# Edge tiles padded per source block to pairs instead of groups of four, with per-pair node sums, offsets and PSUM banks

A Trainium2 kernel in raw Bass, reviewed for correctness before it was run.

## The reference

~~~python
import numpy as np
import jax
import jax.numpy as jnp
def _softmax(x, axis=-1):
    return jax.nn.softmax(x, axis=axis)
def _gelu(x):
    return jax.nn.gelu(x, approximate=True)
def _silu(x):
    return jax.nn.silu(x)
def _sigmoid(x):
    return jax.nn.sigmoid(x)
def _layernorm(x, axis=-1, eps=1e-05):
    m = jnp.mean(x, axis=axis, keepdims=True)
    v = jnp.var(x, axis=axis, keepdims=True)
    return (x - m) / jnp.sqrt(v + eps)
def _scatter_add(tgt, idx, src, axis=0):
    return tgt.at[idx].add(src)
def _segment_sum(src, seg, n):
    return jax.ops.segment_sum(src, seg, n)
kernel_name = 'mk_gnn_preln_d2_gnn_r8_896af3'
def setup_inputs(seed: int=0):
    np.random.seed(seed)
    _w = jnp.asarray
    def _rec_inputs():
        import jax
        import jax.numpy as jnp
        _gk = jax.random.key(seed)
        x = -8.776e-05 + 1 * jax.random.normal(jax.random.fold_in(_gk, 1), (1250, 512), jnp.float32)
        _s = jax.random.randint(jax.random.fold_in(_gk, 2), (20000,), 0, 1250, jnp.int32)
        _d = jax.random.randint(jax.random.fold_in(_gk, 3), (20000,), 0, 1250, jnp.int32)
        _loop = jnp.arange(1250, dtype=jnp.int32)
        src = jnp.concatenate([_s, _d, _loop])
        dst = jnp.concatenate([_d, _s, _loop])
        _o = jnp.argsort(dst, stable=True)
        src = src[_o]
        dst = dst[_o]
        edge_weight = jax.random.uniform(jax.random.fold_in(_gk, 13), (41250,), jnp.float32, 0.0, 0.999998)
        return (x, src, dst, edge_weight)
    x, src, dst, edge_weight = _rec_inputs()
    def _L0_gnn_setup():
        import jax, jax.numpy as jnp
        import numpy as np
        N_NODES = 1250
        N_EDGES = 20000
        D_FEAT = 512
        OUT_CH = 512
        key = jax.random.key(seed)
        k1, k2, k3, k4 = jax.random.split(key, 4)
        x = jax.random.normal(k1, (N_NODES, D_FEAT), dtype=jnp.float32)
        edge_index = jax.random.randint(k2, (N_EDGES, 2), 0, N_NODES, dtype=jnp.int64)
        W = jax.random.normal(k3, (OUT_CH, 2 * D_FEAT), dtype=jnp.float32) / np.sqrt(2 * D_FEAT)
        b = jax.random.normal(k4, (OUT_CH,), dtype=jnp.float32) * 0.01
        return {'x': x, 'edge_index': edge_index, 'num_local_nodes': N_NODES, 'W': W, 'b': b}
    _L0_gnn_all = _L0_gnn_setup()
    _L0_gnn_in = {k: v for k, v in _L0_gnn_all.items() if k in ('W', 'b')}
    del _L0_gnn_all
    def _L1_gnn_setup():
        import jax, jax.numpy as jnp
        import numpy as np
        N_NODES = 12500
        N_EDGES = 50000
        IN_FT = 512
        OUT_FT = 512
        key = jax.random.key(seed)
        k_feat, k_ei, k_ew, k_w, k_a = jax.random.split(key, 5)
        feat = jax.random.normal(k_feat, (N_NODES, IN_FT), dtype=jnp.float32)
        edge_index = jax.random.randint(k_ei, (2, N_EDGES), 0, N_NODES, dtype=jnp.int64)
        edge_weight = jax.random.uniform(k_ew, (N_EDGES,), dtype=jnp.float32)
        bound = float(np.sqrt(6.0 / (IN_FT + OUT_FT)))
        W = jax.random.uniform(k_w, (OUT_FT, IN_FT), dtype=jnp.float32, minval=-bound, maxval=bound)
        alpha = jnp.array(0.25, dtype=jnp.float32)
        return {'feat': feat, 'edge_index': edge_index, 'edge_weight': edge_weight, 'num_nodes': N_NODES, 'W': W, 'alpha': alpha}
    _L1_gnn_all = _L1_gnn_setup()
    _L1_gnn_in = {k: v for k, v in _L1_gnn_all.items() if k in ('W', 'alpha')}
    del _L1_gnn_all
    return {'x': x, 'src': src, 'dst': dst, 'edge_weight': edge_weight, 'L0_gnn_W': _L0_gnn_in['W'], 'L0_gnn_b': _L0_gnn_in['b'], 'L1_gnn_W': _L1_gnn_in['W'], 'L1_gnn_alpha': _L1_gnn_in['alpha']}
def reference(x, src, dst, edge_weight, L0_gnn_W, L0_gnn_b, L1_gnn_W, L1_gnn_alpha):
    import jax
    import jax.numpy as jnp
    def _L0_gnn_ref(x, edge_index, num_local_nodes, W, b):
        import jax, jax.numpy as jnp
        import numpy as np
        N_NODES = 1250
        N_EDGES = 20000
        D_FEAT = 512
        OUT_CH = 512
        src = edge_index[:, 0]
        tgt = edge_index[:, 1]
        x_i = x[src]
        x_j = x[tgt]
        x_ij = jnp.concatenate([x_i, x_j], axis=1)
        m_ij = jax.nn.relu(x_ij @ W.T + b)
        out = jax.ops.segment_sum(m_ij, src, num_segments=num_local_nodes)
        return out
    def _L1_gnn_ref(feat, edge_index, edge_weight, num_nodes, W, alpha):
        import jax, jax.numpy as jnp
        import numpy as np
        N_NODES = 12500
        N_EDGES = 50000
        IN_FT = 512
        OUT_FT = 512
        h = jnp.einsum('ni,oi->no', feat, W)
        row, col = (edge_index[0], edge_index[1])
        msgs = h[row] * edge_weight[:, None]
        out = jax.ops.segment_sum(msgs, col, num_segments=num_nodes)
        return jnp.where(out >= 0, out, alpha * out)
    edge_index = jnp.stack([src, dst])
    edge_index_t = jnp.stack([src, dst], axis=1)
    h = jnp.maximum(_layernorm(x, axis=-1), 0.0)
    x = x + _L0_gnn_ref(h, edge_index_t, 1250, L0_gnn_W, L0_gnn_b)
    h = jnp.maximum(_layernorm(x, axis=-1), 0.0)
    x = x + _L1_gnn_ref(h, edge_index, edge_weight, 1250, L1_gnn_W, L1_gnn_alpha)
    return x
_drawn_inputs = setup_inputs
def setup_inputs(seed=0):
    import zlib
    import numpy as np
    out = dict(_drawn_inputs(seed))
    spreads = {}
    factors = {'L0_gnn_b': 3.811}
    for name, (base, spread) in spreads.items():
        noise = np.random.default_rng([zlib.crc32(name.encode()), seed]).standard_normal(out[name].shape)
        drawn = base * np.exp(spread * noise) if base else spread * noise
        out[name] = jnp.asarray(drawn.astype(out[name].dtype))
    for name, factor in factors.items():
        out[name] = (out[name] * factor).astype(out[name].dtype)
    return out
~~~

## The kernel before

This version passed the check below.

Parts that the change does not touch are left out, as marked.

~~~python
from contextlib import ExitStack
import concourse.bass as bass
from concourse import mybir
ALU = mybir.AluOpType
ACT = mybir.ActivationFunctionType
AX = mybir.AxisListType
F32 = mybir.dt.float32
F32R = mybir.dt.float32r
BF16 = mybir.dt.bfloat16
F16 = mybir.dt.float16
I32 = mybir.dt.int32
P = 128
N = 1250
D = 512
E = 41250
BN = 125
NBLK = N // BN
NBKT = NBLK * NBLK
EROWS = 125
ECOLS = E // EROWS
TILE = 128
GRP = 4
MAXT = (E + (TILE - 1) * NBKT) // TILE + NBLK * (GRP - 1)
NGRP = MAXT // GRP
NT = NGRP * GRP
FIELDS = 2
COUNT_COLS = 15
NCOUNT = ECOLS // COUNT_COLS
CCOL = 15
DMA_COLS = 10
PE_COLS = CCOL - DMA_COLS
PIECES = 5
RING = 5
NEXT = 3
NCHUNK = ECOLS // CCOL
UNROLL = 6
KC = D // P
OHW = BN + 1
MAGIC = 12582912.0
EPS = 1e-5
IN_RANGE = "the offsets come from counts of started blocks and buckets, 1 to 10 or 100 by construction"
assert EROWS * ECOLS == E and NCOUNT * COUNT_COLS == ECOLS and NCHUNK * CCOL == ECOLS and NCHUNK % 2 == 0 and (NGRP - 4) % UNROLL == 0
def build(nc, x, src, dst, edge_weight, w0, b0, w1, alpha, out):
    table_dram = nc.dram_tensor("edge_table", [P * NT, FIELDS], F32).ap()
    with ExitStack() as top:
        def sb(name, shape, dt, scope=top, side="left"):
            return scope.enter_context(nc.sbuf_tensor(name, shape, dt, side=side))
        def sem(name):
            return top.enter_context(nc.semaphore(name))
        S = sb("S", [P, NBLK, D], F32)
        ident = sb("ident", [P, P], F32)
        iota = sb("iota", [P, NT], F32)
        local_s = sb("local_s", [P, NT], F32)
        local_d = sb("local_d", [P, NT], F32)
        weight_h = sb("weight_h", [P, NT], F32R)
        weight_l = sb("weight_l", [P, NT], F32)
        expand_at = sb("expand_at", [1, NGRP, 2 * GRP], I32)
        gather_at = sb("gather_at", [1, NGRP, 2 * GRP], I32)
        ident_b = sb("ident_b", [P, P], BF16)
        alpha_t = sb("alpha_t", [P, 1], F32)
# ... lines 61 to 70 left out
        with ExitStack() as scope:
# ... lines 72 to 117 left out
            psum = scope.enter_context(nc.psum_tensor("psum1", [P, 8, 512], F32))
# ... lines 119 to 165 left out
            with nc.Block() as block:
# ... lines 167 to 185 left out
                def _(pool):
                    pool.iota(iota[:], [[1, NT]], base=0, channel_multiplier=0,
                              allow_small_or_imprecise_dtypes=True).then_inc(consts, 1)
                    pool.memset(raw[:], 0.0).then_inc(cleared, 1)
                    pool.memset(ones[:], 1.0).then_inc(pool_own, 1)
# ... lines 191 to 195 left out
                    pool.iota(bkt_small[:, 0:1], [[0, 1]], base=0, channel_multiplier=1,
                              allow_small_or_imprecise_dtypes=True).then_inc(consts, 1)
                    pool.iota(minus_no[:], [[0, 1]], base=-1, channel_multiplier=-1,
                              allow_small_or_imprecise_dtypes=True).then_inc(consts, 1)
                    pool.wait_ge(cleared_dram, 16)
                    with pool.Fori(0, NCHUNK // 2) as it:
                        for k in range(2):
# ... lines 203 to 205 left out
                            for c in range(DMA_COLS):
                                pool.indirect_dma_start(
                                    table_dram[:, :], bass.IndirectOffsetOnAxis(ap=stage_row[k][:, c:c + 1], axis=0),
                                    stage_pay[k][:, c, :], None).then_inc(scattered[k], 16)
                @block.vector
                def _(dve):
# ... lines 212 to 216 left out
                    dve.memset(eps_t[:], EPS).then_inc(dconst, 1)
                    dve.memset(ones_row[:], 1.0).then_inc(dconst, 1)
                    dve.wait_ge(edges_in, 32)
                    own(dve.tensor_copy(node_f[:, 0, :], src_i[:]))
# ... lines 221 to 227 left out
                    for c in range(NCOUNT):
# ... lines 229 to 231 left out
                        dve.tensor_tensor(onehot[c % 2][:],
                                          bucket[:, c * COUNT_COLS:(c + 1) * COUNT_COLS].unsqueeze(2).to_broadcast(shape),
                                          iota[0:EROWS, 0:NBKT].unsqueeze(1).to_broadcast(shape), ALU.is_equal).then_inc(hot_ready, 1)
                    for k in range(2):
                        own(dve.scalar_tensor_tensor(out=blk_b[:, k, :], in0=blk_a[:, k, :], scalar=-float(BN),
                                                     in1=node_f[:, k, :], op0=ALU.mult, op1=ALU.add))
                    own(dve.tensor_scalar(pieces[:, :, 0], blk_b[:, 0, :], 1.0, None, ALU.add))
                    own(dve.tensor_scalar(pieces[:, :, 1], blk_b[:, 1, :], 1.0, float(TILE), ALU.add, ALU.mult))
                    own(dve.tensor_tensor(payload[:, :, 0], pieces[:, :, 0], pieces[:, :, 1], ALU.add))
                    dve.wait_ge(weight_in, 16)
                    own(dve.tensor_copy(payload[:, :, 1], weight[:]))
                    left = weight[:]
                    for k in range(2, PIECES):
                        own(dve.tensor_copy(pieces[:, :, k], left))
                        if k < PIECES - 1:
                            own(dve.tensor_tensor(blk_b[:, k % 2, :], left, pieces[:, :, k], ALU.subtract))
                            left = blk_b[:, k % 2, :]
                    own(dve.tensor_copy(iota_h[:], iota[0:EROWS, :]))
                    dve.wait_ge(counted, 1)
                    dve.tensor_copy(row_count[:], count_ps).then_inc(count_out, 1)
                    dve.wait_ge(totals, 1)
                    own(dve.tensor_scalar(zt[:], total_ps, (TILE - 1) / 2, 1.0 / TILE, ALU.add, ALU.mult))
                    own(dve.tensor_scalar(tiles_to[:], zt[:], MAGIC, None, ALU.add))
                    own(dve.tensor_scalar(tiles_of[:], tiles_to[:], -MAGIC, None, ALU.add))
                    in_blk, grp_a, grp_b, grp_to, start = (blk_small[:, k, :] for k in range(5))
                    own(dve.tensor_reduce(in_blk, tiles_of.rearrange("p (s d) -> p s d", s=NBLK), AX.X, ALU.add))
                    own(dve.tensor_scalar(grp_a, in_blk, (GRP - 1) / 2, 1.0 / GRP, ALU.add, ALU.mult))
                    own(dve.tensor_scalar(grp_b, grp_a, MAGIC, None, ALU.add))
                    own(dve.tensor_scalar(grp_a, grp_b, -MAGIC, None, ALU.add))
                    own(dve.tensor_tensor_scan(grp_to, ones_row[:, 0:NBLK], grp_a, 0.0, ALU.mult, ALU.add))
                    own(dve.tensor_tensor(grp_b, grp_to, grp_a, ALU.subtract))
                    own(dve.tensor_tensor_scan(tiles_to[:], ones_row[:], tiles_of[:], 0.0, ALU.mult, ALU.add))
                    own(dve.tensor_tensor(zt[:], tiles_to[:], tiles_of[:], ALU.subtract))
                    first_of_blk = zt.rearrange("p (s d) -> p s d", s=NBLK)[:, :, 0]
                    own(dve.scalar_tensor_tensor(out=start, in0=grp_b, scalar=float(GRP), in1=first_of_blk,
                                                 op0=ALU.mult, op1=ALU.subtract))
                    own(dve.tensor_tensor(tile_base.rearrange("p (s d) -> p s d", s=NBLK),
                                          zt.rearrange("p (s d) -> p s d", s=NBLK),
                                          start.unsqueeze(2).to_broadcast([EROWS, NBLK, NBLK]), ALU.add))
                    dve.scalar_tensor_tensor(out=slot_next[0][:], in0=tile_base[:], scalar=float(TILE), in1=above_ps,
                                             op0=ALU.mult, op1=ALU.add).then_inc(slot_step, 1)
                    dve.wait_ge(std_ready, 1)
                    dve.reciprocal(rstd[0:BN, :], sums[:, 2, :]).then_inc(rstd_ready, 1)
                    dve.wait_ge(rstd_ready, 1)
                    dve.tensor_tensor(shift[0:BN, :], neg_mean[0:BN, :], rstd[0:BN, :], ALU.mult).then_inc(rstd_ready, 1)
                    def hot_column(m, k, i, first):
                        r = (k * PE_COLS + i) % RING
                        if not first:
                            dve.wait_ge(placed, m * PE_COLS + (i + 1 - RING))
                        c = DMA_COLS + i
                        dve.tensor_scalar(hot_tile[r][:], iota_h[:], tile_no[k][:, c:c + 1], None, ALU.is_equal)
                        dve.tensor_scalar(hot_lane[r][:], iota_h[:, 0:TILE], lane[k][:, c:c + 1], None,
                                          ALU.is_equal).then_inc(col_hot, 1)
                    def slots_of_chunk(it, k, first=False, behind=True):
                        m = it * 2 + k
                        for c in range(CCOL):
                            n = it * (2 * CCOL) + (k * CCOL + c)
                            col = bucket[:, c + k * CCOL:c + k * CCOL + 1] if first else bucket[:, bass.ds(n, 1)]
                            now, then = slot_next[c % NEXT], slot_next[(c + 1) % NEXT]
                            dve.wait_ge(slot_step, 1 if first and k + c == 0 else n * 2)
                            dve.scalar_tensor_tensor(out=then[:], in0=iota[0:EROWS, 0:NBKT], scalar=col, in1=now[:],
                                                     op0=ALU.is_equal, op1=ALU.add).then_inc(slot_step, 1)
# ... lines 294 to 306 left out
                        if not (first and k == 0):
                            dve.wait_ge(staged, m * 2)
                        dve.tensor_scalar(whole, slot[k][:], -(TILE - 1) / 2, 1.0 / TILE, ALU.add, ALU.mult).then_inc(slot_math, 1)
                        dve.wait_ge(slot_math, m * 4 + 1)
                        dve.tensor_scalar(shifted, whole, MAGIC, None, ALU.add).then_inc(slot_math, 1)
                        dve.wait_ge(slot_math, m * 4 + 2)
                        dve.tensor_scalar(tile_no[k][:], shifted, -MAGIC, None, ALU.add).then_inc(slot_math, 1)
                        dve.wait_ge(slot_math, m * 4 + 3)
                        dve.scalar_tensor_tensor(out=lane[k][:], in0=tile_no[k][:], scalar=-float(TILE), in1=slot[k][:],
                                                 op0=ALU.mult, op1=ALU.add).then_inc(slot_math, 1)
                        cols = payload[:, k * CCOL:k * CCOL + DMA_COLS, :] if first else \
                            payload[:, bass.ds(m * CCOL, DMA_COLS), :]
                        dve.tensor_copy(stage_pay[k][:], cols).then_inc(staged, 1)
                        dve.wait_ge(slot_math, m * 4 + 4)
                        dve.scalar_tensor_tensor(out=stage_row[k][:], in0=lane[k][:, 0:DMA_COLS], scalar=float(NT),
                                                 in1=tile_no[k][:, 0:DMA_COLS], op0=ALU.mult, op1=ALU.add).then_inc(staged, 1)
                        cols = pieces[:, k * CCOL + DMA_COLS:(k + 1) * CCOL, :] if first else \
                            pieces[:, bass.ds(m * CCOL + DMA_COLS, PE_COLS), :]
# ... lines 325 to 331 left out
                    for i in range(PE_COLS):
                        hot_column(NCHUNK - 1, 1, i, False)
                    dve.wait_ge(consts, 4)
                    dve.wait_ge(base_col, 1)
                    n_bkt, t1, t2, t3, src_start, col_base, dst_coef, all_one = (bkt_small[:, i:i + 1] for i in range(8))
                    own(dve.tensor_copy(col_base, base_col_ps))
                    own(dve.tensor_scalar(started[:], iota[0:NBKT, :], col_base, None, ALU.is_ge))
                    own(dve.tensor_scalar(t1, n_bkt, -(NBLK - 1) / 2, 1.0 / NBLK, ALU.add, ALU.mult))
                    own(dve.tensor_scalar(t2, t1, MAGIC, None, ALU.add))
                    own(dve.tensor_scalar(t3, t2, -MAGIC, -float(NBLK), ALU.add, ALU.mult))
                    own(dve.tensor_tensor(t1, n_bkt, t3, ALU.add))
                    own(dve.tensor_scalar(src_start, t1, 0.0, None, ALU.is_equal))
                    own(dve.tensor_scalar(dst_coef, src_start, -float(NBLK), 1.0, ALU.mult, ALU.add))
                    dve.memset(all_one, 1.0).then_inc(started_ready, 1)
                    dve.wait_ge(tables_ps, 1)
                    own(dve.tensor_scalar(expand_at[:, :, 0:GRP], psum[0:1, 1, 0:NT].rearrange("p (g j) -> p g j", j=GRP),
                                          float(NBLK - 1), float(D), ALU.add, ALU.mult))
                    own(dve.tensor_scalar(gather_at[:, :, 0:GRP], psum[0:1, 7, 0:NT].rearrange("p (g j) -> p g j", j=GRP),
                                          -1.0, float(BN), ALU.add, ALU.mult))
                    for at in (expand_at, gather_at):
                        own(dve.tensor_scalar(at[:, :, GRP], psum[0:1, 6, 0:NGRP], -1.0, float(D), ALU.add, ALU.mult))
                    dve.wait_ge(placed, NCHUNK * PE_COLS)
                    dve.wait_ge(table_in, 16)
                    own(dve.tensor_tensor(code, code, code_ps, ALU.add))
                    own(dve.tensor_tensor(weight_all, weight_all, weight_ps, ALU.add))
                    own(dve.tensor_scalar(local_s[:], code, -(TILE - 2) / 2, 1.0 / TILE, ALU.add, ALU.mult))
                    own(dve.tensor_scalar(weight_l[:], local_s[:], MAGIC, None, ALU.add))
                    own(dve.tensor_scalar(local_d[:], weight_l[:], -MAGIC, None, ALU.add))
                    own(dve.scalar_tensor_tensor(out=local_s[:], in0=local_d[:], scalar=-float(TILE), in1=code,
                                                 op0=ALU.mult, op1=ALU.add))
                    own(dve.tensor_copy(weight_h[:], weight_all))
                    own(dve.tensor_tensor(weight_l[:], weight_all, weight_h[:].bitcast(F32), ALU.subtract))
                @block.tensor
                def _(pe):
                    pe.wait_ge(ab_out, 1)
                    for c in range(NCOUNT):
                        pe.wait_ge(hot_ready, c + 1)
                        for k in range(COUNT_COLS):
                            mm = pe.matmul(count_ps, ident_b[0:EROWS, 0:EROWS], onehot[c % 2][:, k, :],
                                           start=(c == 0 and k == 0), stop=(c == NCOUNT - 1 and k == COUNT_COLS - 1))
                        mm.then_inc(counted if c == NCOUNT - 1 else hot_used, 1)
                    pe.wait_ge(count_out, 1)
                    pe.wait_ge(consts, 3)
                    pe.matmul(total_ps, ones[0:EROWS, 0:EROWS], row_count[:], start=True, stop=True)
                    pe.matmul(above_ps, before[0:EROWS, 0:EROWS], row_count[:], start=True, stop=True).then_inc(totals, 1)
                    pe.wait_ge(w_loaded, 16)
                    for i in range(2 * KC):
# ... lines 379 to 383 left out
                    pe.wait_ge(small_in, 32)
                    def place(it, cols, first=False):
                        for i in cols:
                            pe.wait_ge(pieces_ready, it * (2 * PE_COLS) + i + 1)
# ... lines 388 to 402 left out
                    with pe.Fori(1, NCHUNK // 2) as it:
# ... lines 404 to 406 left out
                        for c in range(KC):
                            mm = pe.transpose(psum[:, 4, c * BN:(c + 1) * BN], h1[:, c * P:(c + 1) * P], ident[0:BN, 0:BN])
                        mm.then_inc(tr_ready, 1)
                        place(it, range(0, 2))
# ... lines 411 to 413 left out
                        product(b, 1)
                        place(it, range(4, 6))
                        for m in range(2):
                            pe.wait_ge(ab_hi_out, b * 2 + m + 1)
                            pe.matmul(psum[0:BN, 6 + m, :], minus_ident[0:BN, 0:BN],
                                      (a_hi, b_hi)[m][:, bass.ds(b * D, D)], start=False, stop=True,
                                      skip_group_check=True).then_inc(ab_low, 1)
                        place(it, range(6, 10))
                    pe.matmul(base_col_ps, tile_base[0:1, :], ones[0:1, 0:1], start=True, stop=True).then_inc(base_col, 1)
                    pe.wait_ge(started_ready, 1)
                    pe.wait_ge(ab_out, 2 * NBLK + 1)
                    pe.matmul(psum[0:1, 1, 0:NT], bkt_small[:, 6:7], started[:], start=True, stop=True)
                    pe.matmul(psum[0:1, 6, 0:NGRP], bkt_small[:, 4:5], started[:, 0:NT:GRP], start=True, stop=True)
                    pe.matmul(psum[0:1, 7, 0:NT], bkt_small[:, 7:8], started[:], start=True, stop=True).then_inc(tables_ps, 1)
                @block.scalar
                def _(act):
                    act.wait_ge(consts, 3)
                    act.copy(ident_b[:], ident[:]).then_inc(ab_out, 1)
                    act.mul(minus_ident[:], ident[:], -1.0).then_inc(act_own, 1)
                    act.wait_ge(x_in, 16)
                    steps = 1
                    for b in range(NBLK):
                        act.wait_ge(act_own, steps)
                        act.activation(h1[:], S[0:BN, b, :], ACT.Identity, accum_out=sums[:, 0, b:b + 1]).then_inc(act_own, 1)
                        steps += 1
                    act.wait_ge(act_own, steps)
                    act.mul(neg_mean[0:BN, :], sums[:, 0, :], -1.0 / D).then_inc(act_own, 1)
                    steps += 1
                    for b in range(NBLK):
                        act.wait_ge(act_own, steps)
                        act.activation(h1[:], S[0:BN, b, :], ACT.Square, bias=neg_mean[0:BN, b:b + 1],
                                       accum_out=sums[:, 1, b:b + 1]).then_inc(act_own, 1)
                        steps += 1
                    act.wait_ge(act_own, steps)
# ... lines 448 to 450 left out
                    for i in range(2 * KC):
                        act.wait_ge(tr_ready, i + 1)
                        act.copy(w0T[:, i, :], psum[:, 4 + i % 2, :]).then_inc(tr_out, 1)
                    act.wait_ge(rstd_ready, 2)
                    def pieces_of(it, cols):
# ... lines 456 to 461 left out
                    def out_of_psum(b, m, part, done):
                        cols = bass.ds(b * D, D)
                        act.copy((a_hi, b_hi, a_lo, b_lo)[2 * part + m][:, cols], psum[0:BN, 6 + m, :]).then_inc(done, 1)
                    pieces_of(0, range(2 * PE_COLS))
                    with act.Fori(1, NCHUNK // 2) as it:
                        b = it - 1
                        act.wait_ge(tr_ready, b + 2 * KC)
                        act.activation(h1[:], S.rearrange("p b d -> p (b d)")[0:BN, bass.ds(b * D, D)], ACT.Relu,
                                       bias=shift[0:BN, bass.ds(b, 1)], scale=rstd[0:BN, bass.ds(b, 1)]).then_inc(h_ready, 1)
                        pieces_of(it, range(0, 2))
                        act.wait_ge(tr_ready, b + 2 * KC + 1)
                        act.copy(h1T[:], psum[:, 4, 0:KC * BN].rearrange("p (c n) -> p c n", c=KC)).then_inc(tr_out, 1)
                        pieces_of(it, range(2, 4))
                        act.wait_ge(ab_ps, b * 2 + 1)
# ... lines 476 to 485 left out
        M = sb("M", [BN, NBKT, BN], F32, scope)
# ... lines 487 to 497 left out
        edge_ps = [psum_scope.enter_context(nc.psum_tensor(f"edge_ps{k}", [P, D], F32)) for k in range(GRP)]
        spread_ps = psum_scope.enter_context(nc.psum_tensor("spread_ps", [BN, GRP * P], F32))
        node_ps = [psum_scope.enter_context(nc.psum_tensor(f"node_ps{k}", [BN, D], F32)) for k in range(2)]
        m_ps = psum_scope.enter_context(nc.psum_tensor("m_ps", [BN, GRP, P], F32))
# ... lines 502 to 516 left out
        with nc.Block() as block:
            @block.gpsimd
            def _(pool):
                def group(g, k, first=False):
                    pool.wait_ge(hots_d, g + 1)
                    if not first:
                        pool.wait_ge(m_ready, g)
                    for f, part in enumerate((weight_h[:].bitcast(F32), weight_l)):
                        pool.tensor_tensor(hot_w[:, f], hot_d[k][:],
                                           part[:, bass.ds(g * GRP, GRP)].unsqueeze(2).to_broadcast([P, GRP, OHW]),
                                           ALU.mult).then_inc(hots_w, 1)
                group(0, 0, first=True)
                pool.memset(M[:], 0.0).then_inc(m_clear, 1)
                group(1, 1)
                with pool.Fori(1, NGRP // 2) as it:
                    group(it * 2, 0)
                    group(it * 2 + 1, 1)
            @block.tensor
            def _(pe):
                def spread(row, g):
                    pe.matmul(spread_ps[:], ident_b[0:NGRP, bass.ds(g, 1)].to_broadcast([NGRP, BN]), row[:],
                              start=True, stop=True).then_inc(spread_ready, 1)
                def sum_tile(g, j, k):
                    pe.wait_ge(lo_ready, g * GRP + j + 1)
                    pe.matmul(node_ps[k][:], hot_s[k][:, j, 0:BN], msg_hi[j][:], start=(j == 0), stop=False)
                    pe.matmul(node_ps[k][:], hot_s[k][:, j, 0:BN], msg_lo[j][:], start=False,
                              stop=(j == GRP - 1)).then_inc(tile_summed, 1)
                def weights(g, k):
                    pe.wait_ge(hots_w, g * 2 + 2)
                    for j in range(GRP):
                        for f in range(2):
                            mm = pe.matmul(m_ps[:, j, 0:OHW], hot_s[k][:, j, 0:BN], hot_w[:, f, j, :],
                                           start=(f == 0), stop=(f == 1))
                    mm.then_inc(m_ready, 1)
                def offsets(g):
                    _, at = nc.values_load_multi_w_load_instructions(
                        expand_at[0:1, bass.ds(g, 1), 0:GRP + 1].rearrange("p g j -> p (g j)"),
                        engines=[mybir.EngineType.PE], min_val=0, max_val=(NBLK - 1) * D,
                        skip_runtime_bounds_check_because=IN_RANGE)
                    return at
                def group(g, k, at, first=False, last=False, load_next=False):
                    a_rows = bass.ds(at[GRP], D)
                    at_next = None
                    for j in range(GRP):
                        b_rows = bass.ds(at[j], D)
                        ts, td = turned_s[k][:, j * P:(j + 1) * P], turned_d[k][:, j * P:(j + 1) * P]
                        if j == 0:
                            pe.wait_ge(turned, g * 2 + 1)
                        pe.matmul(edge_ps[j][:], td, b_hi[:, b_rows], start=True, stop=False)
                        pe.matmul(edge_ps[j][:], td, b_lo[:, b_rows], start=False, stop=False)
                        if j == 0:
                            pe.wait_ge(turned, g * 2 + 2)
                        pe.matmul(edge_ps[j][:], ts, a_hi[:, a_rows], start=False, stop=False)
                        pe.matmul(edge_ps[j][:], ts, a_lo[:, a_rows], start=False, stop=True).then_inc(edge_ready, 1)
                        if j == 0 and not last:
                            pe.wait_ge(squared, g * 2 + 2)
                            spread(row_d, g + 1)
                        if j == 1 and not last:
                            pe.wait_ge(squared, g * 2 + 3)
                            spread(row_s, g + 1)
                        if j >= 2:
                            sum_tile(g, j - 2, k)
                        elif not first:
                            sum_tile(g - 1, j + 2, 1 - k)
                        if j == 1 and not first:
                            weights(g - 1, 1 - k)
                        if j == 1 and load_next:
                            at_next = offsets(g + 1)
                    return at_next
# ... lines 586 to 606 left out
            def _(act):
# ... lines 608 to 610 left out
                def one_hot_of(n, hot):
                    act.wait_ge(squared, n)
                    act.activation(hot[:], square[:], ACT.Relu, bias=1.0, scale=-1.0).then_inc(turned, 1)
                def group(g, k, last=False):
                    for j in range(GRP):
                        act.wait_ge(edge_ready, g * GRP + j + 1)
                        act.activation(msg_hi[j][:], edge_ps[j][:], ACT.Relu).then_inc(hi_ready, 1)
                        if not last:
                            if j == 0:
# ... lines 620 to 625 left out
                            if j == 2:
                                one_hot_of(g * 2 + 4, turned_s[1 - k])
                for f, row in enumerate((row_d, row_s)):
                    act.wait_ge(rows_ps, f + 1)
                    act.copy(row[:], edge_ps[f][0:NGRP, :]).then_inc(rows_out, 1)
                square_of(1)
                one_hot_of(1, turned_d[0])
                act.wait_ge(turned, 1)
                square_of(2)
                one_hot_of(2, turned_s[0])
                group(0, 0)
                group(1, 1)
                with act.Fori(0, (NGRP - 4) // UNROLL) as it:
                    for i in range(UNROLL):
                        group(it * UNROLL + 2 + i, i % 2)
                group(NGRP - 2, 0)
                group(NGRP - 1, 1, last=True)
            @block.vector
            def _(dve):
                def offsets(g):
                    _, at = nc.values_load_multi_w_load_instructions(
                        gather_at[0:1, bass.ds(g, 1), 0:GRP + 1].rearrange("p g j -> p (g j)"),
                        engines=[mybir.EngineType.DVE], min_val=0, max_val=(NBKT - 1) * BN,
                        skip_runtime_bounds_check_because=IN_RANGE)
                    return at
                def add_sums(g, k, at, first=False):
                    dve.wait_ge(tile_summed, g * GRP + GRP)
                    if not first:
                        dve.wait_ge(node_added, g)
                    row = nc.s_assert_within(at[GRP], 0, (NBLK - 1) * D, skip_runtime_bounds_check_because=IN_RANGE)
                    rows = S.rearrange("p b d -> p (b d)")[0:BN, bass.ds(row, D)]
                    dve.tensor_tensor(rows, rows, node_ps[k][:], ALU.add).then_inc(node_added, 1)
                def add_weights(g, at, first=False):
                    flat = M.rearrange("p b n -> p (b n)")
                    dve.wait_ge(m_ready, g + 1)
                    for j in range(GRP):
                        if first and j == 0:
                            dve.wait_ge(m_clear, 1)
                        else:
                            dve.wait_ge(m_added, g * GRP + j)
                        part = flat[:, bass.ds(at[j], BN)]
                        dve.tensor_tensor(part, part, m_ps[:, j, 0:BN], ALU.add).then_inc(m_added, 1)
                def make_hots(hot, local, g):
                    return dve.tensor_tensor(hot[:], iota[:, 1:1 + OHW].unsqueeze(1).to_broadcast([P, GRP, OHW]),
                                             local[:, bass.ds(g * GRP, GRP)].unsqueeze(2).to_broadcast([P, GRP, OHW]),
                                             ALU.is_equal)
                def group(g, k, before, first=False, second=False, last=False):
                    for j in range(GRP):
                        dve.wait_ge(hi_ready, g * GRP + j + 1)
                        dve.scalar_tensor_tensor(out=msg_lo[j][:], in0=edge_ps[j][:], scalar=0.0,
                                                 in1=msg_hi[j][:].bitcast(F32), op0=ALU.max,
                                                 op1=ALU.subtract).then_inc(lo_ready, 1)
                        if j == 0 and not last:
                            if not first:
                                dve.wait_ge(hots_w, g * 2)
                            make_hots(hot_d[1 - k], local_d, g + 1).then_inc(hots_d, 1)
                        if j == 1:
                            if not last:
                                if not first:
                                    dve.wait_ge(m_ready, g)
                                make_hots(hot_s[1 - k], local_s, g + 1)
                            if not first:
                                add_sums(g - 1, 1 - k, before, first=second)
                        if j == 2 and not first:
                            add_weights(g - 1, before, first=second)
                make_hots(hot_d[0], local_d, 0).then_inc(hots_d, 1)
                make_hots(hot_s[0], local_s, 0)
                group(0, 0, None, first=True)
                group(1, 1, offsets(0), second=True)
                with dve.Fori(0, (NGRP - 4) // UNROLL) as it:
                    for i in range(UNROLL):
                        group(it * UNROLL + 2 + i, i % 2, offsets(it * UNROLL + 1 + i))
                group(NGRP - 2, 0, offsets(NGRP - 3))
                group(NGRP - 1, 1, offsets(NGRP - 2), last=True)
                at = offsets(NGRP - 1)
                add_weights(NGRP - 1, at)
                add_sums(NGRP - 1, 1, at)
        psum_scope.close()
        scope_ab.close()
        with ExitStack() as tail:
            def sb3(name, shape, dt):
                return sb(name, shape, dt, tail, "right")
            G = sb3("G", [BN, NBLK, D], F32)
            w1_in = sb3("w1_in", [P, KC, D], F32)
            w1T = sb3("w1T", [P, KC, D], F32)
            h2 = [sb3(f"h2_{k}", [BN, D], F32) for k in range(2)]
            h2T = [sb3(f"h2T{k}", [P, KC, BN], F32) for k in range(2)]
            result = [sb3(f"result{k}", [BN, D], F32) for k in range(2)]
            neg_part = sb3("neg_part", [BN, D], F32)
# ... lines 715 to 717 left out
            psum = tail.enter_context(nc.psum_tensor("psum3", [P, 8, 512], F32))
# ... lines 719 to 732 left out
            with nc.Block() as block:
# ... lines 734 to 742 left out
                def _(dve):
# ... lines 744 to 752 left out
                    dve.scalar_tensor_tensor(out=shift[0:BN, :], in0=mv[:, :, 0], scalar=-1.0, in1=rstd[0:BN, :],
                                             op0=ALU.mult, op1=ALU.mult).then_inc(rstd3, 1)
                    for b in range(NBLK):
                        o = psum[0:BN, 4 + b % 4, :]
# ... lines 757 to 760 left out
                        if b >= 1:
                            dve.wait_ge(out_ready, b)
                        dve.tensor_scalar(neg_part[:], o, 0.0, alpha_t[0:BN, :], ALU.min, ALU.mult).then_inc(out_step, 1)
                        dve.wait_ge(out_step, 2 * b + 1)
                        dve.scalar_tensor_tensor(out=res[:], in0=o, scalar=0.0, in1=neg_part[:], op0=ALU.max,
# ... lines 766 to 769 left out
                def _(act):
                    act.wait_ge(var_ready, NBLK)
                    act.activation(std[:], mv[:, :, 1], ACT.Sqrt, bias=eps_t[0:BN, :]).then_inc(std3, 1)
                    for i in range(KC):
                        act.wait_ge(tr3, i + 1)
                        act.copy(w1T[:, i, :], psum[:, i % 2, :]).then_inc(tr3_out, 1)
                    act.wait_ge(rstd3, 2)
                    for b in range(NBLK):
# ... lines 778 to 781 left out
                        if b >= 1:
                            act.wait_ge(g_ps, b)
                            act.copy(G[:, b - 1, :], psum[0:BN, 2 + (b - 1) % 2, :]).then_inc(g_out, 1)
                        act.wait_ge(tr3, KC + b + 1)
                        act.copy(h2T[b % 2][:], psum[:, b % 2, 0:KC * BN].rearrange("p (c n) -> p c n", c=KC)).then_inc(tr3_out, 1)
                    act.wait_ge(g_ps, NBLK)
                    act.copy(G[:, NBLK - 1, :], psum[0:BN, 2 + (NBLK - 1) % 2, :]).then_inc(g_out, 1)
                @block.tensor
                def _(pe):
# ... lines 791 to 825 left out
_INS = ['x', 'src', 'dst', 'edge_weight', 'L0_gnn_W', 'L0_gnn_b', 'L1_gnn_W', 'L1_gnn_alpha']
def kernel(**inputs):
# ... lines 828 to 833 left out
    for name in _INS:
        a = _np.ascontiguousarray(inputs[name])
        arrays[f"in_{name}_dram"] = a
        args.append(nc.dram_tensor(f"in_{name}_dram", a.shape, _mybir.dt.from_np(a.dtype), kind="ExternalInput").ap())
    out = nc.dram_tensor("out_dram", (N, D), F32, kind="ExternalOutput").ap()
# ... lines 839 to 842 left out
~~~

## The change

Each source block's edge tiles were rounded up to a multiple of four so that one group of four shared one source block. Rounding to pairs lowers the worst-case tile count from 451 to 431 and the group count from 112 to 108. Each group now carries two source-block offsets, one per pair. The two `node_ps` banks hold the two pairs of a group instead of alternating by group, and the Vector engine adds each bank to its own rows of `S`.

~~~diff
--- before.py
+++ after.py
@@ -19,10 +19,11 @@
 EROWS = 125
 ECOLS = E // EROWS
 TILE = 128
 GRP = 4
-MAXT = (E + (TILE - 1) * NBKT) // TILE + NBLK * (GRP - 1)
-NGRP = MAXT // GRP
+PAIR = 2
+MAXT = (E + (TILE - 1) * NBKT) // TILE + NBLK * (PAIR - 1)
+NGRP = -(-MAXT // GRP)
 NT = NGRP * GRP
 FIELDS = 2
 COUNT_COLS = 15
 NCOUNT = ECOLS // COUNT_COLS
@@ -32,9 +33,9 @@
 PIECES = 5
 RING = 5
 NEXT = 3
 NCHUNK = ECOLS // CCOL
-UNROLL = 6
+UNROLL = 4
 KC = D // P
 OHW = BN + 1
 MAGIC = 12582912.0
 EPS = 1e-5
@@ -252,19 +253,19 @@
                     dve.wait_ge(totals, 1)
                     own(dve.tensor_scalar(zt[:], total_ps, (TILE - 1) / 2, 1.0 / TILE, ALU.add, ALU.mult))
                     own(dve.tensor_scalar(tiles_to[:], zt[:], MAGIC, None, ALU.add))
                     own(dve.tensor_scalar(tiles_of[:], tiles_to[:], -MAGIC, None, ALU.add))
-                    in_blk, grp_a, grp_b, grp_to, start = (blk_small[:, k, :] for k in range(5))
+                    in_blk, pair_a, pair_b, pair_to, start = (blk_small[:, k, :] for k in range(5))
                     own(dve.tensor_reduce(in_blk, tiles_of.rearrange("p (s d) -> p s d", s=NBLK), AX.X, ALU.add))
-                    own(dve.tensor_scalar(grp_a, in_blk, (GRP - 1) / 2, 1.0 / GRP, ALU.add, ALU.mult))
-                    own(dve.tensor_scalar(grp_b, grp_a, MAGIC, None, ALU.add))
-                    own(dve.tensor_scalar(grp_a, grp_b, -MAGIC, None, ALU.add))
-                    own(dve.tensor_tensor_scan(grp_to, ones_row[:, 0:NBLK], grp_a, 0.0, ALU.mult, ALU.add))
-                    own(dve.tensor_tensor(grp_b, grp_to, grp_a, ALU.subtract))
+                    own(dve.tensor_scalar(pair_a, in_blk, (PAIR - 1) / 2, 1.0 / PAIR, ALU.add, ALU.mult))
+                    own(dve.tensor_scalar(pair_b, pair_a, MAGIC, None, ALU.add))
+                    own(dve.tensor_scalar(pair_a, pair_b, -MAGIC, None, ALU.add))
+                    own(dve.tensor_tensor_scan(pair_to, ones_row[:, 0:NBLK], pair_a, 0.0, ALU.mult, ALU.add))
+                    own(dve.tensor_tensor(pair_b, pair_to, pair_a, ALU.subtract))
                     own(dve.tensor_tensor_scan(tiles_to[:], ones_row[:], tiles_of[:], 0.0, ALU.mult, ALU.add))
                     own(dve.tensor_tensor(zt[:], tiles_to[:], tiles_of[:], ALU.subtract))
                     first_of_blk = zt.rearrange("p (s d) -> p s d", s=NBLK)[:, :, 0]
-                    own(dve.scalar_tensor_tensor(out=start, in0=grp_b, scalar=float(GRP), in1=first_of_blk,
+                    own(dve.scalar_tensor_tensor(out=start, in0=pair_b, scalar=float(PAIR), in1=first_of_blk,
                                                  op0=ALU.mult, op1=ALU.subtract))
                     own(dve.tensor_tensor(tile_base.rearrange("p (s d) -> p s d", s=NBLK),
                                           zt.rearrange("p (s d) -> p s d", s=NBLK),
                                           start.unsqueeze(2).to_broadcast([EROWS, NBLK, NBLK]), ALU.add))
@@ -348,9 +349,10 @@
                                           float(NBLK - 1), float(D), ALU.add, ALU.mult))
                     own(dve.tensor_scalar(gather_at[:, :, 0:GRP], psum[0:1, 7, 0:NT].rearrange("p (g j) -> p g j", j=GRP),
                                           -1.0, float(BN), ALU.add, ALU.mult))
                     for at in (expand_at, gather_at):
-                        own(dve.tensor_scalar(at[:, :, GRP], psum[0:1, 6, 0:NGRP], -1.0, float(D), ALU.add, ALU.mult))
+                        own(dve.tensor_scalar(at[:, :, GRP:GRP + 2],
+                                              psum[0:1, 6, 0:NT // PAIR].rearrange("p (g h) -> p g h", h=2), -1.0, float(D), ALU.add, ALU.mult))
                     dve.wait_ge(placed, NCHUNK * PE_COLS)
                     dve.wait_ge(table_in, 16)
                     own(dve.tensor_tensor(code, code, code_ps, ALU.add))
                     own(dve.tensor_tensor(weight_all, weight_all, weight_ps, ALU.add))
@@ -422,9 +424,9 @@
                     pe.matmul(base_col_ps, tile_base[0:1, :], ones[0:1, 0:1], start=True, stop=True).then_inc(base_col, 1)
                     pe.wait_ge(started_ready, 1)
                     pe.wait_ge(ab_out, 2 * NBLK + 1)
                     pe.matmul(psum[0:1, 1, 0:NT], bkt_small[:, 6:7], started[:], start=True, stop=True)
-                    pe.matmul(psum[0:1, 6, 0:NGRP], bkt_small[:, 4:5], started[:, 0:NT:GRP], start=True, stop=True)
+                    pe.matmul(psum[0:1, 6, 0:NT // PAIR], bkt_small[:, 4:5], started[:, 0:NT:PAIR], start=True, stop=True)
                     pe.matmul(psum[0:1, 7, 0:NT], bkt_small[:, 7:8], started[:], start=True, stop=True).then_inc(tables_ps, 1)
                 @block.scalar
                 def _(act):
                     act.wait_ge(consts, 3)
@@ -537,11 +539,12 @@
                     pe.matmul(spread_ps[:], ident_b[0:NGRP, bass.ds(g, 1)].to_broadcast([NGRP, BN]), row[:],
                               start=True, stop=True).then_inc(spread_ready, 1)
                 def sum_tile(g, j, k):
                     pe.wait_ge(lo_ready, g * GRP + j + 1)
-                    pe.matmul(node_ps[k][:], hot_s[k][:, j, 0:BN], msg_hi[j][:], start=(j == 0), stop=False)
-                    pe.matmul(node_ps[k][:], hot_s[k][:, j, 0:BN], msg_lo[j][:], start=False,
-                              stop=(j == GRP - 1)).then_inc(tile_summed, 1)
+                    sums = node_ps[j // PAIR]
+                    pe.matmul(sums[:], hot_s[k][:, j, 0:BN], msg_hi[j][:], start=(j % PAIR == 0), stop=False)
+                    pe.matmul(sums[:], hot_s[k][:, j, 0:BN], msg_lo[j][:], start=False,
+                              stop=(j % PAIR == PAIR - 1)).then_inc(tile_summed, 1)
                 def weights(g, k):
                     pe.wait_ge(hots_w, g * 2 + 2)
                     for j in range(GRP):
                         for f in range(2):
@@ -549,16 +552,16 @@
                                            start=(f == 0), stop=(f == 1))
                     mm.then_inc(m_ready, 1)
                 def offsets(g):
                     _, at = nc.values_load_multi_w_load_instructions(
-                        expand_at[0:1, bass.ds(g, 1), 0:GRP + 1].rearrange("p g j -> p (g j)"),
+                        expand_at[0:1, bass.ds(g, 1), 0:GRP + 2].rearrange("p g j -> p (g j)"),
                         engines=[mybir.EngineType.PE], min_val=0, max_val=(NBLK - 1) * D,
                         skip_runtime_bounds_check_because=IN_RANGE)
                     return at
                 def group(g, k, at, first=False, last=False, load_next=False):
-                    a_rows = bass.ds(at[GRP], D)
                     at_next = None
                     for j in range(GRP):
+                        a_rows = bass.ds(at[GRP + j // PAIR], D)
                         b_rows = bass.ds(at[j], D)
                         ts, td = turned_s[k][:, j * P:(j + 1) * P], turned_d[k][:, j * P:(j + 1) * P]
                         if j == 0:
                             pe.wait_ge(turned, g * 2 + 1)
@@ -641,21 +644,21 @@
                 group(NGRP - 2, 0)
                 group(NGRP - 1, 1, last=True)
             @block.vector
             def _(dve):
-                def offsets(g):
+                def offsets(g, first, count):
                     _, at = nc.values_load_multi_w_load_instructions(
-                        gather_at[0:1, bass.ds(g, 1), 0:GRP + 1].rearrange("p g j -> p (g j)"),
+                        gather_at[0:1, bass.ds(g, 1), first:first + count].rearrange("p g j -> p (g j)"),
                         engines=[mybir.EngineType.DVE], min_val=0, max_val=(NBKT - 1) * BN,
                         skip_runtime_bounds_check_because=IN_RANGE)
                     return at
-                def add_sums(g, k, at, first=False):
-                    dve.wait_ge(tile_summed, g * GRP + GRP)
+                def add_sums(g, h, at, first=False):
+                    dve.wait_ge(tile_summed, g * GRP + (h + 1) * PAIR)
                     if not first:
-                        dve.wait_ge(node_added, g)
-                    row = nc.s_assert_within(at[GRP], 0, (NBLK - 1) * D, skip_runtime_bounds_check_because=IN_RANGE)
+                        dve.wait_ge(node_added, g * 2 + h)
+                    row = nc.s_assert_within(at, 0, (NBLK - 1) * D, skip_runtime_bounds_check_because=IN_RANGE)
                     rows = S.rearrange("p b d -> p (b d)")[0:BN, bass.ds(row, D)]
-                    dve.tensor_tensor(rows, rows, node_ps[k][:], ALU.add).then_inc(node_added, 1)
+                    dve.tensor_tensor(rows, rows, node_ps[h][:], ALU.add).then_inc(node_added, 1)
                 def add_weights(g, at, first=False):
                     flat = M.rearrange("p b n -> p (b n)")
                     dve.wait_ge(m_ready, g + 1)
                     for j in range(GRP):
@@ -668,10 +671,12 @@
                 def make_hots(hot, local, g):
                     return dve.tensor_tensor(hot[:], iota[:, 1:1 + OHW].unsqueeze(1).to_broadcast([P, GRP, OHW]),
                                              local[:, bass.ds(g * GRP, GRP)].unsqueeze(2).to_broadcast([P, GRP, OHW]),
                                              ALU.is_equal)
-                def group(g, k, before, first=False, second=False, last=False):
+                def group(g, k, first=False, second=False, last=False):
                     for j in range(GRP):
+                        if j == 0 and not first:
+                            before = offsets(g - 1, 0, GRP + 2)
                         dve.wait_ge(hi_ready, g * GRP + j + 1)
                         dve.scalar_tensor_tensor(out=msg_lo[j][:], in0=edge_ps[j][:], scalar=0.0,
                                                  in1=msg_hi[j][:].bitcast(F32), op0=ALU.max,
                                                  op1=ALU.subtract).then_inc(lo_ready, 1)
@@ -684,23 +689,24 @@
                                 if not first:
                                     dve.wait_ge(m_ready, g)
                                 make_hots(hot_s[1 - k], local_s, g + 1)
                             if not first:
-                                add_sums(g - 1, 1 - k, before, first=second)
+                                add_sums(g - 1, 1, before[GRP + 1])
                         if j == 2 and not first:
                             add_weights(g - 1, before, first=second)
+                    add_sums(g, 0, offsets(g, GRP, 1)[0], first=first)
                 make_hots(hot_d[0], local_d, 0).then_inc(hots_d, 1)
                 make_hots(hot_s[0], local_s, 0)
-                group(0, 0, None, first=True)
-                group(1, 1, offsets(0), second=True)
+                group(0, 0, first=True)
+                group(1, 1, second=True)
                 with dve.Fori(0, (NGRP - 4) // UNROLL) as it:
                     for i in range(UNROLL):
-                        group(it * UNROLL + 2 + i, i % 2, offsets(it * UNROLL + 1 + i))
-                group(NGRP - 2, 0, offsets(NGRP - 3))
-                group(NGRP - 1, 1, offsets(NGRP - 2), last=True)
-                at = offsets(NGRP - 1)
-                add_weights(NGRP - 1, at)
-                add_sums(NGRP - 1, 1, at)
+                        group(it * UNROLL + 2 + i, i % 2)
+                group(NGRP - 2, 0)
+                group(NGRP - 1, 1, last=True)
+                before = offsets(NGRP - 1, 0, GRP + 2)
+                add_sums(NGRP - 1, 1, before[GRP + 1])
+                add_weights(NGRP - 1, before)
         psum_scope.close()
         scope_ab.close()
         with ExitStack() as tail:
             def sb3(name, shape, dt):
~~~

## The check

The check is the build for the chip, then a run in the instruction-level simulator with its race detector on. The run must end, and the outputs must be finite and agree with the reference within bounds. The ways it can end:

A. it passes
B. a data race: two accesses to the same memory (SBUF, PSUM or DRAM) that nothing orders, a PSUM bank conflict among them
C. a semaphore race: a wait that different increments can meet, or an increment or clear that is not ordered with a wait and can change what the wait sees
D. deadlock or hang: instructions wait on each other for ever, whether the build finds the cycle, the simulator stops, or the run times out
E. NaN or inf turns up in an output or on the way
F. wrong values: finite, but they differ from the reference by more than the check allows
G. a read of memory that was never written or still holds another tile's data, or an access out of bounds
H. the build refuses the kernel: no space, an operand or instruction that the hardware rules do not allow, or a check of the builder such as low-precision accumulation
I. the chip stops the program with an error

## The review, before the run

**Sizes.** Tiles before padding are at most (41250 + 12700) // 128 = 421. One pad tile for each of ten blocks gives `MAXT` = 431, `NGRP` = 108 and `NT` = 432. (108 − 4) % 4 = 0, so the Vector loop makes 26 trips, covering groups 2 to 105, and 106 and 107 follow. `UNROLL` is even, so `i % 2` keeps parity. The Pool loop needs an even `NGRP`, and 108 is even. 432 fp32 columns fit one bank.

**Layout.** `(in_blk + 0.5) / 2` rounds to ceil(in_blk / 2): 4 gives 2.25 and then 2, while 5 gives 2.75 and then 3. `start` uses `float(PAIR)`, so every block begins on an even tile. Sampling `started[:, 0:NT:PAIR]` yields 216 columns, which rearrange to [1, 108, 2]. They land in columns 4 and 5 of the 8-wide `expand_at` and `gather_at`. PE uses `at[GRP + j // PAIR]`, which matches. Trailing tiles stay in bucket 99, so all offsets remain in range.

**`node_ps`, the place that deserves the least trust.** The banks were double-buffered by group parity; each is now refilled in every group, and PE never waits on `node_added`.
- Bank 0: PE's `sum_tile(g, 0)` waits `lo_ready` ≥ 4g+1. That increment comes from `msg_lo[0]` of Vector group g. The previous reader, `add_sums(g - 1, 0)`, ends Vector group g−1, so it is earlier in the same in-order queue.
- Bank 1: `sum_tile(g, 2)` waits `lo_ready` ≥ 4g+3, from `msg_lo[2]`. The previous reader, `add_sums(g - 1, 1)`, runs at j == 1 of that same Vector group, so it is earlier.

Both rest on a later Vector increment covering earlier Vector instructions. The passing version already relies on that. `make_hots(hot_s[0], local_s, 0)` carries no increment and is published only by the next `lo_ready`.

Reads follow writes: `add_sums(g, h)` waits `tile_summed` ≥ 4g + 2(h+1), and PE increments once per tile.

The Trainium skill's page "PSUM — Partial Sum Buffer" says a starting matmul clears the written-bits over its whole bank. Here start falls on j = 0 and j = 2, in separate banks, and each group stops at j = 1 or 3 before the other reopens its bank. No two groups interleave in a bank. The eight banks are 4 edge, 1 spread, 2 node and 1 `m_ps`.

**`node_added`.** The order is (0,0) unwaited, (0,1) waits 1, (1,0) waits 2, (1,1) waits 3. In general (g,h) waits 2g+h, which is exactly the number of earlier adds. The read-modify-write on `S` is therefore ordered even when both pairs hit one block.

**Deadlock.** The new wait at the end of Vector group g needs `tile_summed` 4g+2, issued by PE at j == 3 of group g. PE needs `lo_ready` 4g+2 and, earlier, 4g, both already given. Its `weights(g - 1)` needs `hots_w` 2g, which depends on `hots_d` ≥ g from Vector group g−2. `turned` and `squared` come from Scalar work that does not wait on this add. The j == 1 wait for 4g sits where it did before. Group 0 needs only `sum_tile(0, 0)` and `sum_tile(0, 1)`, both inside PE group 0. The final (107,1) needs the last two PE tiles, which the old tail already awaited.

**Other buffers.** `hot_s`, `hot_d`, `hot_w`, `m_ps`, `msg_hi`, `msg_lo` and `edge_ps` keep their old waits. `add_weights` still takes `at[0..3]` and its `m_added` counts are unchanged. `before` is unset only in group 0, where nothing uses it.

**Registers and build.** PE may hold 12 offsets across `load_next` instead of 10; Vector loads 6 plus 1 per group. The one-element `offsets(g, GRP, 1)[0]` assumes a list comes back, as it did for five. The smaller unroll offsets the extra loads. This is a small remaining risk.

**Numerics.** Each bank sums two tiles instead of four before an fp32 add, so only the rounding order changes.

A 0.89, B 0.03, C 0.01, D 0.02, E 0.005, F 0.015, G 0.01, H 0.015, I 0.005.

Forecast: A

## The result

The version passed the check.

## Which parts matter

Each of these was run through the same check:

- the change without its part at lines 352 to 426 (from `own(dve.tensor_scalar(at[:, :, GRP], psum[0:1, 6, 0:NGRP], -1.0, float`) of the kernel before: read memory that it had not written, or went out of bounds ("RuntimeError: Attempt to read data for sbuf tensor expand_at (id: 13) accessed memory that's partially uninitialized")
- the change without its part at lines 541 to 553 (from `pe.matmul(node_ps[k][:], hot_s[k][:, j, 0:BN], msg_hi[j][:], start=(j `) of the kernel before: was refused by the build ("IndexError: tuple index out of range /   line 844, in kernel: build(nc, *args, out) /   line 536, in build: @block.tensor")

## Why

**Refill of `node_ps`.** No printed PE line waits on `node_added`, so the order comes from `lo_ready`. PE opens bank 0 for group g in `sum_tile(g, 0)`, after `pe.wait_ge(lo_ready, g * GRP + j + 1)` reaches 4g+1. The Vector instruction that gives that count is the first `msg_lo` write of group g. The previous reader, `add_sums(g, 0, offsets(g, GRP, 1)[0], first=first)` called in group g−1, precedes it in the Vector queue.

Bank 1 opens at 4g+3, which the third `msg_lo` write gives. Its previous reader, `add_sums(g - 1, 1, before[GRP + 1])`, sits at j == 1 of the same Vector group and so comes earlier.

The position of those calls in the in-order Vector queue is the guard. If the pair-0 add moved below the next group's first `msg_lo` write, PE could restart bank 0 while Vector still had to read it. That variant was not run.

**Accumulation.** `start=(j % PAIR == 0)` opens each bank once per group, at j = 0 and j = 2, and the second tile of each pair closes it. With the old `start=(j == 0)` and the new bank choice, bank 1 would never be opened afresh and would carry earlier sums along. This was not run alone.

**Read-modify-write of `S`.** The adds run (0,0), (0,1), (1,0), (1,1) and so on. `dve.wait_ge(node_added, g * 2 + h)` equals the number of adds before each one, up to 215 for (107,1). Had the wait stayed at g, an add could have read rows that the preceding add had not finished. This was not run.

**No cycle at the new wait.** In Vector code the pair-0 add of group g stands after all four `msg_lo` writes of that group. It waits for `tile_summed` 4g+2, which PE gives at j == 3 of group g. PE needs `lo_ready` 4g+2 for it, already given, and the Pool products for `weights(g - 1, 1 - k)`, whose `hots_d` increment came from Vector group g−2. The fourth `msg_lo` write has also waited for `hi_ready` 4g+4, which follows PE's edge products at j == 3 of group g. PE is then past its earlier waits of that group, so this wait does not depend on the left-out Scalar lines 620 to 625.

**Offset tables.** Two pair offsets need two columns, written by `at[:, :, GRP:GRP + 2]` from 216 sampled columns. Two runs bear on this:
- Without the part at lines 352 to 426, the simulator stopped on `expand_at` as "partially uninitialized". Column 5 is then never written, while PE loads `0:GRP + 2`.
- Without the part at lines 541 to 553, the build stopped with "IndexError: tuple index out of range" in the tensor block. This fits PE loading five values while `at[GRP + j // PAIR]` asks for index 5.

The writer, the load width and the index must therefore move together.

**Sizes.** `MAXT` is 431. Rounding down would give 107 groups and 428 tiles, below the bound, and 103 is not divisible by 4. Rounding up gives 108, and 104 divides by `UNROLL = 4`. The old `UNROLL = 6` leaves remainder 2, which the assert refuses by arithmetic.

**Not settled.** The second run removed the `sum_tile` edit together with the load width and failed before any matmul ran. No run isolates the bank assignment, the `node_added` count or the place of the pair-0 add; for those the evidence is the passing check and the reading above.

## On a chip

The refill of each `node_ps` bank relies on a later Vector instruction's increment also covering an earlier Vector read of that bank. The Trainium skill's page "PSUM — Partial Sum Buffer" describes VectorE's queue as strict FIFO, and says that two engines on one bank and quadrant at once raise an error on the chip, so an overlap may show there as an error. The page also reports wrong data near the edge of an overlap without the error, and a refill that lands wholly before the read would raise none, so the values must be compared too. Any gain in speed is also open; nothing shown measures it.

## The review in hindsight

The forecast was right. The deciding step was placing each previous reader against the `lo_ready` increment that frees its bank: "The previous reader, `add_sums(g - 1, 0)`, ends Vector group g−1, so it is earlier in the same in-order queue." The count "(g,h) waits 2g+h, which is exactly the number of earlier adds" closed the second doubt.

Of the columns it traced, "They land in columns 4 and 5", column 5 is the one that was missing when the writing part or the load part was left out.

One claim rests on lines not printed: that `turned` and `squared` "come from Scalar work that does not wait on this add". The `square_of` lines are left out, but the conclusion does not need them: the Vector engine has already waited for `hi_ready` 4g+4, so PE has passed its `turned` and `squared` waits of group g. The worry about "a list" was harmless: the error text speaks of a tuple, and the one-element load indexed with `[0]` built.

## What to carry to other kernels

When a buffer goes from alternating by group to being refilled in every group, find the exact increment that lets the writer reopen it, check that the last reader stands before that increment in its own engine's code, and check that the increment belongs to an engine instruction whose completion covers that read. When a table gains a column, check its writer, the width of every load and every index together: the two runs with a part left out failed on exactly such a mismatch. Recount semaphore waits whenever one add per trip becomes two.
